# A change to a kernel

A Trainium2 kernel in Tile for eight cores. Each change is traced through the code before it is run; then its result is given, and at the end why.

## The inputs

From the reference program:

~~~python
kernel_name = 'mk_seq_preln_d1_jaxref_r4_847eed'
~~~

The reference program's inputs, by name, type and shape, before any split over the cores:

~~~text
L0_attn_hidden_states: bfloat16 [4, 1024, 512]
L0_attn_attn_norm_w: bfloat16 [512]
L0_attn_q_w: bfloat16 [512, 512]
L0_attn_k_w: bfloat16 [512, 512]
L0_attn_v_w: bfloat16 [512, 1024]
L0_attn_g_w: bfloat16 [512, 1024]
L0_attn_o_w: bfloat16 [1024, 512]
L0_attn_gnorm_w: bfloat16 [128]
L0_attn_mlp_norm_w: bfloat16 [512]
L0_attn_gate_w: bfloat16 [512, 2816]
L0_attn_down_w: bfloat16 [1408, 512]
L0_ffn_w_gate: bfloat16 [512, 2048]
L0_ffn_w_up: bfloat16 [512, 2048]
L0_ffn_w_down: bfloat16 [2048, 512]
~~~

## The kernel

This version passes the check below.

~~~python
import ml_dtypes
import numpy as np
from concourse import bass, mybir
from concourse.libnrt import (
    PhysicalAddress,
    get_dma_mask_from_physical,
    logical_to_physical_core_id,
)
F = mybir.ActivationFunctionType
A = mybir.AluOpType
BF = mybir.dt.bfloat16
F32 = mybir.dt.float32
U16 = mybir.dt.uint16
POOL, SP = mybir.EngineType.Pool, mybir.EngineType.SP
MANUAL = {mybir.EngineType.PE, mybir.EngineType.DVE, mybir.EngineType.Activation}
ORDERED = MANUAL | {POOL}
GROUP = [list(range(8))]
bf16 = ml_dtypes.bfloat16
D, H, DK, DV, T, INTER, FF = 512, 8, 64, 128, 512, 1408, 2048
def input_shard_spec():
    return {"L0_attn_hidden_states": (("core_a", "core_b"), "hbm", None)}
def _peer(arm, r):
    ph = logical_to_physical_core_id(
        arm.logical - arm.logical % 8 + r, arm.node_id_4, trn_type="TRN2"
    )
    return PhysicalAddress.from_phys(ph), get_dma_mask_from_physical(arm.pa.phys, ph)
def _inbound(arm, r):
    ph = logical_to_physical_core_id(
        arm.logical - arm.logical % 8 + r, arm.node_id_4, trn_type="TRN2"
    )
    return bin(get_dma_mask_from_physical(ph, arm.pa.phys)).count("1")
def _tables():
    gamma = 1.0 - 2.0 ** (-5.0 - np.arange(H))
    inv = 1.0 / 10000.0 ** (np.arange(0, DK, 2) / DK)
    p = np.arange(128)
    sgn = np.where(p % 64 < 32, -1.0, 1.0)
    rqs, rks, epss = [], [], []
    for half in range(2):
        t = np.arange(T) + T * half
        ang = t[None, :] * inv[p % 32][:, None]
        cos, sin = np.cos(ang), np.sin(ang) * sgn[:, None]
        rqs.append(np.stack([cos, sin], 1) * DK**-0.5)
        rk = np.zeros((128, 4, 2, T))
        for ft in range(4):
            g = gamma[2 * ft + p // 64][:, None] ** (T - t[None, :].astype(np.float64))
            rk[:, ft, 0] = cos * g
            rk[:, ft, 1] = sin * g
        rks.append(rk)
        ii = (np.arange(4)[None, :] * 128 + p[:, None]).astype(np.float64) + T * half
        split = gamma.reshape(4, 2).T.reshape(H)
        epss.append(1e-6 * split[None, None, :] ** (2.0 * (T - ii[:, :, None])))
    perm = np.zeros((128, 128))
    perm[p, p ^ 32] = 1.0
    caus = (p[None, :] >= p[:, None]).astype(np.float64)
    return (
        np.concatenate(rqs).reshape(256, 1024).astype(bf16),
        np.concatenate(rks).reshape(256, 4096).astype(bf16),
        np.concatenate([np.eye(128), perm, caus], 1).astype(bf16),
        np.concatenate(epss).reshape(256, 32).astype(np.float32),
    )
def kernel(tc, ins, outs):
    nc = tc.nc
    g = {k[3:]: v for k, v in ins.items()}
    x_in, out = g["attn_hidden_states"], outs[0]
    rq_np, rk_np, mats_np, eps_np = _tables()
    rq_d = nc.inline_tensor(rq_np, name="rope_q")
    rk_d = nc.inline_tensor(rk_np, name="rope_k")
    mats_d = nc.inline_tensor(mats_np, name="mats")
    eps_d = nc.inline_tensor(eps_np, name="epst")
    def load(dst, src):
        nc.sync.dma_start(out=dst, in_=src)
    def wview(name):
        return g[name].rearrange("(k p) n -> p k n", p=128)
    with (
        tc.sbuf_pool(name="keep", bufs=1) as kp,
        tc.psum_pool(name="ps", bufs=8) as pp,
    ):
        def psum(dt=F32):
            return pp.tile([128, 512 if dt == F32 else 1024], dt, name="ps", tag="ps")
        warm = kp.tile([128, T], BF, name="warm")
        nc.vector.memset(warm[:], 0.0)
        x = kp.tile([128, 4, D], BF, name="x")
        xs = x_in[0].rearrange("(t p) d -> p t d", p=128)
        mats = kp.tile([128, 384], BF, name="mats_s")
        ident, perm, caus = mats[:, 0:128], mats[:, 128:256], mats[:, 256:384]
        nwa = kp.tile([4, 128], BF, name="nwa")
        nwb = kp.tile([5, 128], BF, name="nwb")
        load(x[:, 0], xs[:, 0])
        load(x[:, 1], xs[:, 1])
        load(mats[:, 0:256], mats_d[:, 0:256])
        load(nwa[:], g["attn_attn_norm_w"].rearrange("(a p) -> a p", p=128))
        epst = kp.tile([128, 4, 8], F32, name="epst_s")
        mhalf = kp.tile([128, 16], F32, name="mhalf")
        nc.vector.memset(mhalf[:], -0.5)
        xp = kp.tile([128, 4, D], F32, name="xp")
        r = kp.tile([128, 4, D], F32, name="r")
        hmT = kp.tile([128, 4, T], BF, name="hmT")
        act = kp.tile([128, 11, T], BF, name="act")
        gate_w = kp.tile([128, 4, 2 * INTER], BF, name="gate_w")
        down_w = kp.tile([128, 11, D], BF, name="down_w")
        wn = kp.tile([128, 16], F32, name="wn")
        V = nc.vector
        ts4 = [slice(t * 128, t * 128 + 128) for t in range(4)]
        def transpose4(dst_ps, src):
            for kt in range(src.shape[-1] // 128):
                nc.tensor.transpose(dst_ps[:, ts(kt)], src[:, ts(kt)], ident)
        def rsqrt(dst, src, eps):
            nc.gpsimd.tensor_scalar(dst, src, eps, None, A.add)
            nc.gpsimd.tensor_tensor(dst, dst, mhalf[:, 0 : dst.shape[-1]], A.pow)
        def ts(i):
            return slice(i * 128, i * 128 + 128)
        def quad(ap_):
            return ap_.rearrange("p (a b) -> p a b", a=4)
        def mlp(ft, lo, hi):
            pg, pu = psum(), psum()
            n = hi - lo
            for dst, off in ((pg, 0), (pu, INTER)):
                for kt in range(4):
                    nc.tensor.matmul(
                        dst[:, 0:n], lhsT=gate_w[:, kt, off + ft * 128 : off + ft * 128 + 128],
                        rhs=hmT[:, kt, lo:hi], start=(kt == 0), stop=(kt == 3),
                    )
            sg = kp.tile([128, T], BF, name="sg", bufs=3)
            nc.scalar.activation(sg[:, 0:n], pg[:, 0:n], F.Silu)
            V.tensor_tensor(act[:, ft, lo:hi], pu[:, 0:n], sg[:, 0:n], A.mult)
        with (
            tc.sbuf_pool(name="attn", bufs=1) as ap,
            tc.manual_schedule(engines=ORDERED),
        ):
            k_w = ap.tile([128, 4, D], BF, name="k_w")
            q_w = ap.tile([128, 4, D], BF, name="q_w")
            v_w = ap.tile([128, 4, 2 * D], BF, name="v_w")
            g_w = ap.tile([128, 4, 2 * D], BF, name="g_w")
            rk = ap.tile([128, 4, 2, T], BF, name="rk")
            rq = ap.tile([128, 2, T], BF, name="rq")
            o_w = ap.tile([128, 8, D], BF, name="o_w")
            load(k_w[:], wview("attn_k_w"))
            load(v_w[:, :, 0:512], wview("attn_v_w")[:, :, 0:512])
            load(x[:, 2], xs[:, 2])
            load(x[:, 3], xs[:, 3])
            load(v_w[:, :, 512:1024], wview("attn_v_w")[:, :, 512:1024])
            load(nwb[0:4, :], g["attn_mlp_norm_w"].rearrange("(a p) -> a p", p=128))
            load(nwb[4:5, :], g["attn_gnorm_w"].rearrange("(a p) -> a p", p=128))
            rows = bass.ds((nc.sync.partition_id() % 2) * 128, 128)
            load(rk[:], rk_d[rows, :].rearrange("p (a b c) -> p a b c", a=4, b=2))
            load(q_w[:], wview("attn_q_w"))
            load(rq[:], rq_d[rows, :].rearrange("p (b c) -> p b c", b=2))
            load(mats[:, 256:384], mats_d[:, 256:384])
            load(g_w[:], wview("attn_g_w"))
            load(epst[:], eps_d[rows, :].rearrange("p (a b) -> p a b", a=4))
            load(o_w[:], wview("attn_o_w"))
            wps = psum()
            def warmup(n, cols):
                for _ in range(n):
                    nc.tensor.matmul(
                        wps[:, 0:cols], lhsT=warm[:, 0:128], rhs=warm[:, 0:cols],
                        start=True, stop=True,
                    )
            mv = ap.tile([128, 4, 2], F32, name="mv")
            sd = ap.tile([128, 4], F32, name="sd")
            rs0 = ap.tile([128, 4], F32, name="rs0")
            r1 = ap.tile([128, 4], F32, name="r1")
            nm = ap.tile([128, 4], F32, name="nm")
            hT3 = ap.tile([128, 3, T], BF, name="hT3")
            hT1 = ap.tile([128, T], BF, name="hT1")
            hT = [hT3[:, k] for k in range(3)] + [hT1[:]]
            sts, xh0 = {}, {}
            def bns(tt):
                sts[tt] = ap.tile([128, 6], F32, name="st", bufs=4)
                V.bn_stats(sts[tt][:], x[:, tt])
            def aggr(tt):
                one = slice(tt, tt + 1)
                V.bn_aggr(mv[:, tt], sts[tt][:])
                V.tensor_scalar(
                    sd[:, one], mv[:, tt, 1:2], 1.0 + 1e-6, 1e-11, A.mult, A.add
                )
                nc.scalar.activation(sd[:, one], sd[:, one], F.Sqrt)
            def normed(tt):
                one = slice(tt, tt + 1)
                V.reciprocal(rs0[:, one], sd[:, one])
                scaled(tt)
            def scaled(tt):
                xh = ap.tile([128, D], BF, name="xh", bufs=4)
                V.tensor_scalar(
                    xh[:], x[:, tt], mv[:, tt, 0:1], rs0[:, tt : tt + 1],
                    A.subtract, A.mult,
                )
                xh0[tt] = xh
            def pool_scale(tt):
                one = slice(tt, tt + 1)
                V.bn_aggr(mv[:, tt], sts[tt][:])
                nc.gpsimd.tensor_scalar(
                    sd[:, one], mv[:, tt, 1:2], 1.0 + 1e-6, 1e-11, A.mult, A.add
                )
                nc.gpsimd.tensor_tensor(rs0[:, one], sd[:, one], mhalf[:, 0:1], A.pow)
            def xtr(tt):
                pt, p1 = psum(BF), psum(BF)
                for kt in range(4):
                    dst = p1[:, 0:128] if kt == 3 else pt[:, ts(kt)]
                    nc.tensor.transpose(dst, xh0[tt][:, ts(kt)], ident)
                xh0[tt] = pt, p1
            def evac(tt):
                pt, p1 = xh0[tt]
                if tt < 2:
                    nc.scalar.activation(
                        hT1[:, ts(tt)], p1[:, 0:128], F.Copy, scale=w1[:, 3:4]
                    )
                else:
                    V.tensor_scalar(hT1[:, ts(tt)], p1[:, 0:128], w1[:, 3:4], None, A.mult)
                V.tensor_tensor(
                    hT3[:, :, ts(tt)], quad(pt[:, 0:512])[:, 0:3],
                    w1[:, 0:3].unsqueeze(2).broadcast_to([128, 3, 128]), A.mult,
                )
            kr = ap.tile([128, 4, T], BF, name="kr")
            qr = ap.tile([128, 4, T], BF, name="qr")
            v = ap.tile([128, 4, 2 * D], BF, name="v")
            gs = ap.tile([128, 4, 2 * D], BF, name="gs")
            raws = {}
            def projmm(w, ft, lo, hi):
                p1 = psum()
                for kt in range(4):
                    nc.tensor.matmul(
                        p1[:, 0 : hi - lo], lhsT=w[:, kt, ts(ft)], rhs=hT[kt][:, lo:hi],
                        start=(kt == 0), stop=(kt == 3),
                    )
                return p1
            def projraw(p1, key, lo, hi):
                if key not in raws:
                    raws[key] = ap.tile([128, T], BF, name="raw", bufs=6)
                nc.scalar.activation(raws[key][:, lo:hi], p1[:, 0 : hi - lo], F.Copy)
            def proj(w, ft, key, lo, hi):
                projraw(projmm(w, ft, lo, hi), key, lo, hi)
            def swap(key, lo=0, hi=T, copy=nc.gpsimd.tensor_copy, blocks=range(4)):
                raw = raws[key]
                if ("s", key) not in raws:
                    raws["s", key] = ap.tile([128, T], BF, name="sw", bufs=5)
                sw = raws["s", key]
                for b in blocks:
                    c = b ^ 1
                    copy(
                        sw[b * 32 : b * 32 + 32, lo:hi], raw[c * 32 : c * 32 + 32, lo:hi]
                    )
            def turn(raw, cs):
                t1 = ap.tile([128, T], BF, name="t1", bufs=6)
                V.tensor_tensor(t1[:], raw[:], cs, A.mult)
                return t1
            def krope(ft):
                key = "k", ft
                t1 = turn(raws.pop(key), rk[:, ft, 0])
                t2 = turn(raws.pop(("s", key)), rk[:, ft, 1])
                V.tensor_tensor(kr[:, ft], t1[:], t2[:], A.add)
            qts = {}
            def qcos(ft):
                qts[ft] = turn(raws.pop(("q", ft)), rq[:, 0])
            def qsin(ft):
                t1 = turn(raws.pop(("s", ("q", ft))), rq[:, 1])
                qts[ft] = qts[ft], t1
            def qadd(ft):
                t1, t2 = qts.pop(ft)
                V.tensor_tensor(qr[:, ft], t1[:], t2[:], A.add)
            def tokproj(w, dst, fn, tt, hf):
                p1 = psum()
                cols = slice(hf * 512, hf * 512 + 512)
                for kt in range(4):
                    nc.tensor.matmul(
                        p1[:], lhsT=hT[kt][:, ts(tt)], rhs=w[:, kt, cols],
                        start=(kt == 0), stop=(kt == 3),
                    )
                nc.scalar.activation(dst[:, tt, cols], p1[:], fn)
            snap = [ap.tile([128, 512], BF, name=f"snap{i}") for i in range(4)]
            recv = ap.tile([128, 512], BF, name="recv")
            nc.gpsimd.memset(recv[:], 0.0)
            kT = ap.tile([128, 4, D], BF, name="kT")
            U = []
            def state(tt):
                U.append(psum())
                for h in range(8):
                    rows = slice(h % 2 * 64, h % 2 * 64 + 64)
                    nc.tensor.matmul(
                        U[tt][rows, ts(h // 2)],
                        lhsT=kT[:, tt, h * 64 : h * 64 + 64], rhs=v[:, tt, ts(h)],
                        start=True, stop=True,
                    )
            def prefix(tt):
                if tt:
                    V.tensor_tensor(snap[tt][:], U[tt][:], snap[tt - 1][:], A.add)
                else:
                    nc.scalar.activation(snap[0][:], U[0][:], F.Copy)
            def ktrans_ft(tt):
                pt = psum(BF)
                for ft in range(4):
                    nc.tensor.transpose(pt[:, ts(ft)], kr[:, ft, ts(tt)], ident)
                if tt < 2:
                    V.tensor_copy(kT[:, tt], pt[:, 0:512])
                else:
                    nc.scalar.activation(kT[:, tt], pt[:, 0:512], F.Copy)
            def gp(i):
                tokproj(g_w, gs, F.Silu, i // 2, i % 2)
            def vp(i):
                tokproj(v_w, v, F.Copy, i // 2, i % 2)
            def kp_(ft, lo, hi):
                proj(k_w, ft, ("k", ft), lo, hi)
            def qp(ft):
                qraw(ft, qmm(ft))
            def qmm(ft):
                return projmm(q_w, ft, 0, T)
            def qraw(ft, p1):
                projraw(p1, ("q", ft), 0, T)
            def shift():
                nc.gpsimd.tensor_tensor(nm[:], mv[:, :, 0], r1[:], A.mult)
                nc.gpsimd.tensor_scalar(nm[:], nm[:], -1.0, None, A.mult)
            def base(c):
                one = slice(c, c + 1)
                nc.scalar.activation(
                    xp[:, c], x[:, c], F.Identity, scale=r1[:, one], bias=nm[:, one]
                )
            bns(0)
            aggr(0)
            warmup(8, 512)
            pw = psum(BF)
            nc.tensor.transpose(pw[:, 0:4], nwa[:], ident[0:4, 0:4])
            w1, w2, wgn = wn[:, 0:4], wn[:, 4:8], wn[:, 8:9]
            warmup(1, 128)
            normed(0)
            xtr(0)
            V.tensor_copy(w1, pw[:, 0:4])
            bns(1)
            evac(0)
            aggr(1)
            normed(1)
            warmup(1, 512)
            for ft in range(4):
                kp_(ft, 0, 128)
            with tc.collective(
                replica_groups=GROUP, shared_outs=[recv[:]], sems=1,
                alternate_barrier_sems=True,
            ) as cc:
                xtr(1)
                evac(1)
                vp(0)
                bns(2)
                pool_scale(2)
                bns(3)
                pool_scale(3)
                scaled(2)
                for ft in range(4):
                    kp_(ft, 128, 256)
                scaled(3)
                for ft in range(3):
                    swap(("k", ft), 0, 256)
                vp(2)
                nc.scalar.activation(sd[:, 2:3], sd[:, 0:1], F.Silu)
                xtr(2)
                evac(2)
                vp(1)
                xtr(3)
                pw2 = psum(BF)
                nc.tensor.transpose(pw2[:, 0:5], nwb[:], ident[0:5, 0:5])
                evac(3)
                V.tensor_copy(wn[:, 4:9], pw2[:, 0:5])
                vp(3)
                for ft in range(4):
                    kp_(ft, 256, 512)
                    if ft < 3:
                        swap(("k", ft), 256, 512)
                swap(("k", 3), copy=nc.scalar.copy)
                vp(4)
                for ft in (0, 1, 3, 2):
                    krope(ft)
                vp(5)
                qp(0)
                swap(("q", 0))
                vp(6)
                vp(7)
                qp(1)
                swap(("q", 1))
                for tt in range(4):
                    ktrans_ft(tt)
                qcos(0)
                qsin(0)
                qp(2)
                swap(("q", 2))
                for tt in range(4):
                    state(tt)
                prefix(0)
                qadd(0)
                qcos(1)
                prefix(1)
                qsin(1)
                prefix(2)
                qadd(1)
                prefix(3)
                qp(3)
                swap(("q", 3), copy=nc.scalar.copy, blocks=(0, 1))
                swap(("q", 3), blocks=(2, 3))
                qcos(2)
                qsin(2)
                qcos(3)
                qadd(2)
                qsin(3)
                qadd(3)
                for arm in tc.SwitchCoreId([POOL], n=128):
                    me = arm.logical % 8
                    if me % 2 == 0:
                        pa, mask = _peer(arm, me + 1)
                        cc.remote_dma(
                            recv[:],
                            snap[3][:],
                            remote_sem=cc.sems[0],
                            pid=pa.pnc, routing_id=pa.rid, dma_engine_mask=mask,
                        )
                    else:
                        cc.wait_entry_barrier(synchronizes=[recv[:]])
                        cc.wait_inc(
                            cc.sems[0], _inbound(arm, me - 1), acquire=[recv[:]]
                        )
            nc.gpsimd.memset(gate_w[:, 0, 0:1], 0.0)
            nc.gpsimd.memset(down_w[:, 0, 0:1], 0.0)
            load(gate_w[:], wview("attn_gate_w"))
            load(down_w[:], wview("attn_down_w"))
            Tc = [recv]
            def carry(c):
                s = ap.tile([128, 512], BF, name=f"Tc{c}")
                nc.gpsimd.tensor_tensor(s[:], snap[c - 1][:], recv[:], A.add)
                Tc.append(s)
            scs, pos, ogs = {}, {}, {}
            scp = {}
            def scores(c, fts=range(4)):
                if 0 in fts:
                    scs[c] = ap.tile([128, 2, 4, 128], BF, name="sc", bufs=4)
                    scp[c] = psum(), psum()
                for u in range(2):
                    rows = slice(u * 64, u * 64 + 64)
                    for i in fts:
                        nc.tensor.matmul(
                            scp[c][u][:, ts(i)], lhsT=kr[rows, i, ts(c)],
                            rhs=qr[rows, i, ts(c)], start=True, stop=True,
                        )
                for u in range(2 if 3 in fts else 0):
                    V.tensor_tensor(
                        scs[c][:, u], quad(scp[c][u][:]),
                        caus.unsqueeze(1).broadcast_to([128, 4, 128]), A.mult,
                    )
            def cross(c, fts=range(4)):
                if 0 in fts:
                    pos[c, 0], pos[c, 1] = psum(), psum()
                for i in fts:
                    for u in range(2):
                        rows = slice(u * 64, u * 64 + 64)
                        nc.tensor.matmul(
                            pos[c, u][:, ts(i)], lhsT=qr[rows, i, ts(c)],
                            rhs=Tc[c][rows, ts(i)],
                            start=(i == 0), stop=False, skip_group_check=True,
                        )
            def attend(c):
                sc = scs.pop(c)
                for u in range(2):
                    for i in range(4):
                        nc.tensor.matmul(
                            pos[c, u][:, ts(i)],
                            lhsT=sc[:, u, i], rhs=v[:, c, ts(2 * i + u)],
                            start=False, stop=True, skip_group_check=True,
                        )
            def squares(c, u):
                ss = ap.tile([128, 4], F32, name="ss", bufs=6)
                rs = ap.tile([128, 4], F32, name="rs", bufs=6)
                for i in range(4):
                    jk = ap.tile([128, 128], BF, name="jk", bufs=2)
                    nc.scalar.activation(
                        jk[:], pos[c, u][:, ts(i)], F.Square, scale=DV**-0.5,
                        accum_out=ss[:, i : i + 1],
                    )
                nc.gpsimd.tensor_tensor(
                    ss[:], ss[:], epst[:, c, u * 4 : u * 4 + 4], A.add
                )
                nc.gpsimd.tensor_tensor(rs[:], ss[:], mhalf[:, 0:4], A.pow)
                rss[c, u] = rs
            rss = {}
            def ogate(c, u):
                if u == 0:
                    ogs[c] = ap.tile([128, 2 * D], BF, name="og", bufs=2)
                rs, p1 = rss.pop((c, u)), pos.pop((c, u))
                for i in range(4):
                    V.scalar_tensor_tensor(
                        ogs[c][:, ts(u * 4 + i)], p1[:, ts(i)], rs[:, i : i + 1],
                        gs[:, c, ts(2 * i + u)], A.mult, A.mult,
                    )
            oTs, ops_, hms = {}, {}, {}
            def otrans(c, us=(0, 1)):
                if c not in oTs:
                    pt = psum(BF)
                    p1 = psum(BF)[:, 0:512] if c == 3 else pt[:, 512:1024]
                    oTs[c] = (pt[:, 0:512], p1), [
                        ap.tile([128, 4, 128], BF, name=f"oT{u}", bufs=3)
                        for u in range(2)
                    ]
                for u in us:
                    transpose4(oTs[c][0][u], ogs[c][:, u * 512 : u * 512 + 512])
            def half(t, u):
                return t[u][:].rearrange("p a b -> p (a b)")
            def oTa(c):
                pts, oT = oTs[c]
                nc.scalar.activation(half(oT, 0), pts[0], F.Copy, scale=wgn)
            def oTb(c):
                pts, oT = oTs[c]
                V.tensor_scalar(half(oT, 1), pts[1], wgn, None, A.mult)
            def oproj(c, us=(0, 1)):
                if 0 in us:
                    ops_[c] = psum()
                for u, i in ((u, i) for u in us for i in range(4)):
                    nc.tensor.matmul(
                        ops_[c][:], lhsT=oTs[c][1][u][:, i], rhs=o_w[:, 2 * i + u],
                        start=(u + i == 0), stop=(u == 1 and i == 3),
                    )
            def resid(c):
                V.tensor_tensor(r[:, c], ops_.pop(c)[:], xp[:, c], A.add)
            def rsq(c):
                jk2 = ap.tile([128, D], BF, name="jk2")
                s2 = ap.tile([128, 3], F32, name="s2", bufs=4)
                nc.scalar.activation(
                    jk2[:], r[:, c], F.Square, scale=D**-0.5, accum_out=s2[:, 0:1]
                )
                rsqrt(s2[:, 1:2], s2[:, 0:1], 1e-6)
                rss[c] = s2
            def hmid(c):
                hm = ap.tile([128, D], BF, name="hm", bufs=2)
                V.tensor_scalar(hm[:], r[:, c], rss.pop(c)[:, 1:2], None, A.mult)
                hms[c] = hm
            def htrans(c):
                pt = psum(BF)
                transpose4(pt, hms.pop(c))
                V.tensor_tensor(
                    hmT[:, :, ts(c)], quad(pt[:, 0:512]),
                    w2.unsqueeze(2).broadcast_to([128, 4, 128]), A.mult,
                )
                nc.gpsimd.tensor_tensor(r[:, c], r[:, c], x[:, c], A.add)
            gp(0)
            gp(1)
            gp(2)
            rsqrt(r1[:], mv[:, :, 1], 1e-5)
            shift()
            base(0)
            carry(1)
            carry(2)
            carry(3)
            for fts in ((0, 1, 2), (3,)):
                scores(0, fts)
                scores(1, fts)
                cross(0, fts)
            gp(3)
            attend(0)
            squares(0, 0)
            squares(0, 1)
            cross(1)
            scores(2)
            attend(1)
            squares(1, 0)
            squares(1, 1)
            gp(4)
            ogate(0, 0)
            gp(5)
            ogate(0, 1)
            gp(6)
            base(1)
            cross(2)
            scores(3)
            otrans(0)
            oTa(0)
            attend(2)
            squares(2, 0)
            squares(2, 1)
            ogate(1, 0)
            oTb(0)
            ogate(1, 1)
            cross(3)
            attend(3)
            squares(3, 0)
            squares(3, 1)
            ogate(2, 0)
            oproj(0)
            otrans(1)
            oTa(1)
            ogate(2, 1)
            oTb(1)
            gp(7)
            resid(0)
            otrans(2)
            oTa(2)
            oTb(2)
            rsq(0)
            ogate(3, 0)
            oproj(1)
            resid(1)
            rsq(1)
            hmid(0)
            oproj(2, [0])
            otrans(3, [0])
            oTa(3)
            base(2)
            ogate(3, 1)
            oproj(2, [1])
            hmid(1)
            otrans(3, [1])
            oTb(3)
            htrans(0)
            oproj(3, [0])
            resid(2)
            htrans(1)
            oproj(3, [1])
            rsq(2)
            base(3)
            hmid(2)
            resid(3)
            rsq(3)
            mlp(0, 0, 256)
            mlp(1, 0, 256)
            htrans(2)
            hmid(3)
            mlp(2, 0, 256)
            mlp(3, 0, 256)
            mlp(4, 0, 256)
            htrans(3)
            for ft in range(5, 11):
                mlp(ft, 0, 256)
            for ft in range(11):
                mlp(ft, 256, 512)
        with (
            tc.sbuf_pool(name="ffn", bufs=1, reuse_waits="tile") as fp,
            tc.manual_schedule(engines=MANUAL),
        ):
            parts = [(0, 0, 512), (1, 0, 512)]
            parts += [(tt, lo, lo + 256) for tt in (2, 3) for lo in (0, 256)]
            every = [
                fp.tile([128, 8, hi - lo], BF, name=f"every{i}")
                for i, (tt, lo, hi) in enumerate(parts)
            ]
            h2T = fp.tile([128, 4, T], BF, name="h2T")
            wg = fp.tile([128, 4, FF], BF, name="wg")
            wu = fp.tile([128, 4, FF], BF, name="wu")
            wd = fp.tile([128, 4, 4, D], BF, name="wd")
            load(wg[:], wview("ffn_w_gate"))
            load(wu[:], wview("ffn_w_up"))
            load(
                wd[:],
                g["ffn_w_down"].rearrange("(b p q) n -> p b q n", p=128, q=4),
            )
            xhs = {}
            def mdown(tt, *mid):
                p1 = psum()
                for ft in range(11):
                    if ft == 4:
                        for fn, arg in mid:
                            fn(arg)
                    nc.tensor.matmul(
                        p1[:], lhsT=act[:, ft, ts(tt)], rhs=down_w[:, ft],
                        start=(ft == 0), stop=(ft == 10),
                    )
                V.tensor_tensor(r[:, tt], p1[:], r[:, tt], A.add)
                st = fp.tile([128, 6], F32, name="st2", bufs=2)
                mv2 = fp.tile([128, 4], F32, name="mv2", bufs=4)
                V.bn_stats(st[:], r[:, tt])
                V.bn_aggr(mv2[:, 0:2], st[:])
                rsqrt(mv2[:, 3:4], mv2[:, 1:2], 1e-5)
                xh = fp.tile([128, D], BF, name="xh2", bufs=2)
                V.tensor_scalar(
                    xh[:], r[:, tt], mv2[:, 0:1], mv2[:, 3:4], A.subtract, A.mult
                )
                xhs[tt] = xh
            def xtrans(tt):
                pt = psum(BF)
                transpose4(pt, xhs.pop(tt))
                nc.scalar.activation(h2T[:, :, ts(tt)], quad(pt[:, 0:512]), F.Copy)
            wgv = wg[:].rearrange("p k (b n q) -> p k b q n", b=4, q=4)
            wuv = wu[:].rearrange("p k (b n q) -> p k b q n", b=4, q=4)
            hhs, hss = {}, {}
            def gateup(gb, q, lo, hi):
                n = hi - lo
                w = 256 // n
                if q == 0:
                    hhs[gb, lo] = (
                        fp.tile([128, 4, 256], BF, name="hh", bufs=3),
                        fp.tile([128, 4, 256], BF, name="a", bufs=3),
                    )
                hh, a = (t_[:, q : q + w, 0:n] for t_ in hhs[gb, lo])
                pg, pu = psum(), psum()
                for dst, wv in ((pg, wgv), (pu, wuv)):
                    for i in range(w):
                        for kt in range(4):
                            nc.tensor.matmul(
                                dst[:, i * n : i * n + n],
                                lhsT=wv[:, kt, gb, q + i], rhs=h2T[:, kt, lo:hi],
                                start=(i == 0 and kt == 0), stop=(kt == 3),
                                skip_group_check=True,
                            )
                sg = kp.tile([128, T], BF, name="sg", bufs=3)
                nc.scalar.activation(sg[:, 0:256], pg[:, 0:256], F.Silu)
                def grp(t_):
                    return t_[:, 0:256].rearrange("p (i t) -> p i t", i=w)
                def mult():
                    V.tensor_tensor(hh, grp(pu), grp(sg), A.mult)
                def mag():
                    nc.scalar.activation(a, hh, F.Abs)
                return mult, mag
            def flip(dst, src):
                nc.scalar.activation(dst, src, F.Copy, scale=-1.0, bias=1.0)
            def sparsify(gb, lo, hi, eng):
                hh, a = hhs.pop((gb, lo))
                n = hi - lo
                sl = slice(0, n)
                def tmp(name, *shape, bufs=2):
                    return fp.tile([128, *shape, 256], BF, name=name, bufs=bufs)[..., sl]
                hs = fp.tile([128, 4, 256], BF, name="hs", bufs=6)
                for tt in range(lo // 128, hi // 128):
                    hss[gb, tt] = hs[:, :, tt * 128 - lo : tt * 128 - lo + 128]
                av = a[:].rearrange("p (i j) t -> p i j t", j=2)[:, :, :, sl]
                mx, mn, g2 = tmp("mx", 2), tmp("mn", 2), tmp("g2", 2, 2)
                dd, D2 = tmp("dd", 2, bufs=1), tmp("D2", 2)
                kpm = tmp("kpm", 2, 2)
                V.tensor_tensor(mx, av[:, :, 0], av[:, :, 1], A.max)
                V.tensor_tensor(mn, av[:, :, 0], av[:, :, 1], A.min)
                V.tensor_tensor(g2[:, :, 1], av[:, :, 0], av[:, :, 1], A.is_ge)
                flip(g2[:, :, 0], g2[:, :, 1])
                yield
                V.tensor_tensor(dd[:, 0], mn[:, 0], mx[:, 1], A.is_ge)
                V.tensor_tensor(dd[:, 1], mn[:, 1], mx[:, 0], A.is_gt)
                V.tensor_tensor(D2, dd, dd[:, ::-1], A.subtract)
                yield
                V.tensor_tensor(
                    kpm, D2.unsqueeze(2).broadcast_to([128, 2, 2, n]), g2, A.is_ge
                )
                yield
                eng.tensor_tensor(
                    hs[:, :, sl], hh[:, :, sl], kpm.rearrange("p i j t -> p (i j) t"),
                    A.mult,
                )
            def sparsify_last(gb, lo, hi):
                hh, a = (t_[:, :, 0 : hi - lo] for t_ in hhs[gb, lo])
                n = hi - lo
                def tmp(name, *shape, bufs=2):
                    return fp.tile([128, *shape, 256], BF, name=name, bufs=bufs)[..., 0:n]
                hs = hss[gb, lo // 128] = tmp("hs", 4, bufs=6)
                mx, mn, g2 = tmp("mx", 2), tmp("mn", 2), tmp("g2", 2, 2)
                dd, D2 = tmp("dd", 2, bufs=1), tmp("D2", 2)
                kpm = tmp("kpm", 2, 2)
                def comp(dst, i, op):
                    V.tensor_tensor(dst, a[:, 2 * i], a[:, 2 * i + 1], op)
                def compare(i):
                    comp(mx[:, i], i, A.max)
                    comp(mn[:, i], i, A.min)
                    comp(g2[:, i, 1], i, A.is_ge)
                    flip(g2[:, i, 0], g2[:, i, 1])
                compare(0)
                yield
                V.tensor_scalar(
                    a[:, 2:4].bitcast(U16), hh[:, 2:4].bitcast(U16), 0x7FFF, None,
                    A.bitwise_and,
                )
                compare(1)
                V.tensor_tensor(dd[:, 0], mn[:, 0], mx[:, 1], A.is_ge)
                V.tensor_tensor(dd[:, 1], mn[:, 1], mx[:, 0], A.is_gt)
                V.tensor_tensor(D2, dd, dd[:, ::-1], A.subtract)
                for i in range(2):
                    V.tensor_tensor(
                        kpm[:, i], D2[:, i].unsqueeze(1).broadcast_to([128, 2, n]),
                        g2[:, i], A.is_ge,
                    )
                for i in range(2):
                    pr = slice(2 * i, 2 * i + 2)
                    V.tensor_tensor(hs[:, pr], hh[:, pr], kpm[:, i], A.mult)
            pd = {}
            def down(gb, tt, halves=((0, 512),)):
                for lo, hi in halves:
                    key = tt, lo
                    if key not in pd:
                        pd[key] = psum()
                    for q in range(4):
                        nc.tensor.matmul(
                            pd[key][:, 0 : hi - lo],
                            lhsT=hss[gb, tt][:, q], rhs=wd[:, gb, q, lo:hi],
                            start=(gb == 0 and q == 0), stop=(gb == 3 and q == 3),
                            skip_group_check=True,
                        )
            mdown(0)
            mdown(1)
            mdown(2)
            mdown(3, (xtrans, 0), (xtrans, 1))
            mags = []
            def flush():
                while mags:
                    mags.pop()()
            def unit(gb, lo, hi, sparse, after=None, dense=0, eng=V, lag=False):
                steps = iter(sparse or ())
                for q in range(0, 4, 256 // (hi - lo)):
                    mult, mag = gateup(gb, q, lo, hi)
                    if dense != 2:
                        next(steps, None)
                    mult()
                    flush()
                    mags.append(mag)
                    if dense:
                        for _ in range(dense % 2 + dense // 2 * 2):
                            next(steps, None)
                    for fn, *args in (after or {}).get(q, ()):
                        fn(*args)
                if not lag:
                    flush()
                return sparsify(gb, lo, hi, eng)
            def finish(cc, i):
                tt, lo, hi = parts[i]
                ob = every[i][:, 0]
                acc = pd[tt, lo][:, 0 : hi - lo]
                if i == 3:
                    nc.scalar.activation(ob, acc, F.Copy)
                elif i > 3:
                    V.tensor_tensor(ob, acc, r[:, tt, lo:hi], A.add)
                else:
                    raw = fp.tile([128, 512], F32, name="raw", bufs=2)[:, 0 : hi - lo]
                    nc.scalar.activation(raw, acc, F.Copy)
                    nc.gpsimd.tensor_tensor(ob, raw, r[:, tt, lo:hi], A.add)
                for arm in tc.SwitchCoreId([POOL, SP], n=128):
                    me = arm.logical % 8
                    if me:
                        pa, mask = _peer(arm, 0)
                        cc.remote_dma(
                            every[i][:, me], ob, remote_sem=cc.sems[i],
                            pid=pa.pnc, routing_id=pa.rid, dma_engine_mask=mask,
                            local_sem=cc.sems[6],
                        )
                    else:
                        if i == 0:
                            cc.wait_entry_barrier(synchronizes=[])
                        cc.wait_inc(
                            cc.sems[i], sum(_inbound(arm, q) for q in range(1, 8)),
                            acquire=[every[i][:]],
                        )
                        nc.sync.dma_start(
                            out=out.rearrange("b (s c p) d -> p (b s) c d", s=2, p=128)[
                                :, :, tt, lo:hi
                            ],
                            in_=every[i][:],
                        )
            sp = unit(0, 0, 256, None)
            for e in every:
                nc.gpsimd.memset(e[:], 0.0)
            rb = fp.tile([128, 256], BF, name="rb")
            nc.gpsimd.tensor_copy(rb[:], r[:, 2, 256:512])
            xtrans(2)
            xtrans(3)
            with tc.collective(
                replica_groups=GROUP, shared_outs=[e[:] for e in every], sems=7,
                alternate_barrier_sems=True,
            ) as cc:
                def pair(gb, tt):
                    return {1: [(down, gb, tt)], 3: [(down, gb, tt + 1)]}
                sp = unit(1, 0, 256, sp)
                sp = unit(2, 0, 256, sp, pair(0, 0))
                sp = unit(3, 0, 256, sp, pair(1, 0))
                kw = dict(dense=1)
                sp = unit(0, 256, 384, sp, {2: [(down, 2, 0)]}, **kw)
                sp = unit(1, 256, 384, sp, {2: [(down, 2, 1)]}, **kw)
                cuts = [c[1:] for c in parts[4:]]
                sp = unit(2, 256, 384, sp, {2: [(down, 3, 0)]}, **kw)
                sp = unit(3, 256, 384, sp, {0: [(finish, cc, 0)], 2: [(down, 3, 1)]}, **kw)
                sp = unit(
                    0, 384, 512, sp, {0: [(finish, cc, 1)], 2: [(down, 0, 2, cuts)]}, **kw
                )
                sp = unit(1, 384, 512, sp, {2: [(down, 1, 2, cuts)]}, **kw)
                sp = unit(
                    2, 384, 512, sp, {2: [(down, 2, 2, cuts)]}, eng=nc.gpsimd, **kw
                )
                mult, mag = gateup(3, 0, 384, 512)
                last = sparsify_last(3, 384, 512)
                next(sp)
                mult()
                mag()
                next(sp)
                next(sp)
                mult, _ = gateup(3, 2, 384, 512)
                down(3, 2, cuts)
                nc.tensor.matmul(
                    pd[2, 256][:, 0:256], lhsT=ident, rhs=rb[:],
                    start=False, stop=True, skip_group_check=True,
                )
                finish(cc, 2)
                next(sp, None)
                next(last)
                mult()
                finish(cc, 3)
                down(0, 3, cuts)
                down(1, 3, cuts)
                for _ in last:
                    pass
                for i, cut in enumerate(cuts):
                    down(2, 3, [cut])
                    down(3, 3, [cut])
                    finish(cc, 4 + i)
                for arm in tc.SwitchCoreId([POOL], n=128):
                    if arm.logical % 8:
                        _, mask = _peer(arm, 0)
                        cc.wait_inc(
                            cc.sems[6], bin(mask).count("1") * len(parts),
                            acquire_for_writing=[e[:, 0] for e in every],
                            block_collective=True,
                        )
~~~

## The check

Each version is built for the chip and then run in the instruction-level simulator with its race detector on. The run must end, and the outputs must be finite and agree with the reference within bounds. A version can fail by a data race, a semaphore race, a deadlock, NaN or inf, wrong values, a read of memory that it has not written, or a refusal by the build. The simulator fills memory that was never written with NaN and refuses most reads of bytes that still belong to an earlier tile. Tile gives a tile its slot at its first write; tiles of one tag take their slots in the order in which the code first writes them, while other ready work may be reordered; a deadlock over slots is found when the kernel is built.

## Change 1, to the kernel above

~~~diff
--- before.py
+++ after.py
@@ -85,7 +85,8 @@
         ident, perm, caus = mats[:, 0:128], mats[:, 128:256], mats[:, 256:384]
         nwa = kp.tile([4, 128], BF, name="nwa")
         nwb = kp.tile([5, 128], BF, name="nwb")
-        load(x[:, 0], xs[:, 0])
+        load(x[:, 0, 0:256], xs[:, 0, 0:256])
+        load(x[:, 0, 256:512], xs[:, 0, 256:512])
         load(x[:, 1], xs[:, 1])
         load(mats[:, 0:256], mats_d[:, 0:256])
         load(nwa[:], g["attn_attn_norm_w"].rearrange("(a p) -> a p", p=128))
@@ -157,24 +158,27 @@
                         start=True, stop=True,
                     )
             mv = ap.tile([128, 4, 2], F32, name="mv")
+            tiny = ap.tile([128, 1], F32, name="tiny")
+            V.memset(tiny[:], 1e-11)
             sd = ap.tile([128, 4], F32, name="sd")
             rs0 = ap.tile([128, 4], F32, name="rs0")
             r1 = ap.tile([128, 4], F32, name="r1")
             nm = ap.tile([128, 4], F32, name="nm")
-            hT3 = ap.tile([128, 3, T], BF, name="hT3")
-            hT1 = ap.tile([128, T], BF, name="hT1")
-            hT = [hT3[:, k] for k in range(3)] + [hT1[:]]
+            hT2 = ap.tile([128, 2, T], BF, name="hT2")
+            hTs = [ap.tile([128, T], BF, name=f"hT{k}") for k in (2, 3)]
+            hT = [hT2[:, k] for k in range(2)] + [t_[:] for t_ in hTs]
             sts, xh0 = {}, {}
             def bns(tt):
-                sts[tt] = ap.tile([128, 6], F32, name="st", bufs=4)
-                V.bn_stats(sts[tt][:], x[:, tt])
+                n = 2 if tt == 0 else 1
+                sts[tt] = ap.tile([128, n, 6], F32, name=f"st{tt}")
+                for i in range(n):
+                    V.bn_stats(sts[tt][:, i], x[:, tt, i * D // n : (i + 1) * D // n])
             def aggr(tt):
                 one = slice(tt, tt + 1)
                 V.bn_aggr(mv[:, tt], sts[tt][:])
-                V.tensor_scalar(
-                    sd[:, one], mv[:, tt, 1:2], 1.0 + 1e-6, 1e-11, A.mult, A.add
-                )
-                nc.scalar.activation(sd[:, one], sd[:, one], F.Sqrt)
+                nc.scalar.activation(
+                    sd[:, one], mv[:, tt, 1:2], F.Sqrt, scale=1.0 + 1e-6, bias=tiny[:]
+                )
             def normed(tt):
                 one = slice(tt, tt + 1)
                 V.reciprocal(rs0[:, one], sd[:, one])
@@ -196,21 +200,21 @@
             def xtr(tt):
                 pt, p1 = psum(BF), psum(BF)
                 for kt in range(4):
-                    dst = p1[:, 0:128] if kt == 3 else pt[:, ts(kt)]
+                    dst = (pt, p1)[kt // 2][:, ts(kt % 2)]
                     nc.tensor.transpose(dst, xh0[tt][:, ts(kt)], ident)
                 xh0[tt] = pt, p1
             def evac(tt):
                 pt, p1 = xh0[tt]
-                if tt < 2:
-                    nc.scalar.activation(
-                        hT1[:, ts(tt)], p1[:, 0:128], F.Copy, scale=w1[:, 3:4]
-                    )
-                else:
-                    V.tensor_scalar(hT1[:, ts(tt)], p1[:, 0:128], w1[:, 3:4], None, A.mult)
                 V.tensor_tensor(
-                    hT3[:, :, ts(tt)], quad(pt[:, 0:512])[:, 0:3],
-                    w1[:, 0:3].unsqueeze(2).broadcast_to([128, 3, 128]), A.mult,
-                )
+                    hT2[:, :, ts(tt)], pt[:, 0:256].rearrange("p (a b) -> p a b", a=2),
+                    w1[:, 0:2].unsqueeze(2).broadcast_to([128, 2, 128]), A.mult,
+                )
+                for k in range(2):
+                    dst, src, w = hTs[k][:, ts(tt)], p1[:, ts(k)], w1[:, k + 2 : k + 3]
+                    if tt < 2:
+                        nc.scalar.activation(dst, src, F.Copy, scale=w)
+                    else:
+                        V.tensor_scalar(dst, src, w, None, A.mult)
             kr = ap.tile([128, 4, T], BF, name="kr")
             qr = ap.tile([128, 4, T], BF, name="qr")
             v = ap.tile([128, 4, 2 * D], BF, name="v")
~~~

### Trace

1. The diff, in order.
 - `load(x[:, 0], ...)` becomes two loads, columns 0:256 and 256:512 of `x[:, 0]`.
 - `tiny`, a [128, 1] F32 tile of `ap`, is new, with a `V.memset` to 1e-11.
 - `hT3` [128, 3, T] and `hT1` [128, T] go. In come `hT2` [128, 2, T], named "hT2", and the list `hTs`, named `f"hT{k}"` for k in (2, 3). `hT` is rebuilt from them.
 - `bns` makes its tile under `f"st{tt}"` with shape [128, n, 6], n = 2 for tt = 0 and 1 otherwise, and runs `bn_stats` n times.
 - `aggr` folds the scale and addend into the Sqrt activation with `bias=tiny[:]`.
 - `xtr` and `evac` split the four transposes two and two over `pt` and `p1`, and `evac` orders the DVE product first, then two copies.

2. Split load. The halves are [128, 256] BF each, and the two together cover all 512 columns of token tile 0. `bns(0)` reads `x[:, 0, 0:256]`, then 256:512, and `scaled(0)` reads all 512. `x` is a pool tile, so each read gets its wait on the load that wrote those bytes. No byte of `x[:, 0]` is left unwritten.

3. Statistics. For tt = 0, n = 2: i = 0 reads `0 * 512 // 2 : 1 * 512 // 2` = 0:256, i = 1 reads 256:512; they write `sts[0][:, 0]` and `sts[0][:, 1]`, six values each. For tt = 3, n = 1: the slice is 0:512 into `[:, 0]`. Does `bn_aggr` see unwritten statistics? It reads `sts[tt][:]`, which is 12 values for tt = 0, all written, and 6 for the others, all written. Equal-sized halves (256 and 256) aggregate to the mean and variance of 512. The four names st0 to st3 give four slots of one, where the old code had one name with `bufs=4`; no tile displaces another. That closes the statistics.

4. `tiny`. Who writes it before `aggr(0)`? `V.memset(tiny[:], 1e-11)` stands before `bns(0)` and covers the only column. The ACT instruction reads it as a [128, 1] pointer bias, which the Trainium skill's ScalarE page describes as fused before the lookup: sqrt(var * (1 + 1e-6) + 1e-11). This is the same value as the old DVE operation gave up to rounding. Input and output are both SBUF F32. It is legal, and ordered by the tile dependency across DVE and ACT.

5. `xtr`. kt = 0, 1 go to `pt[:, 0:128]`, `pt[:, 128:256]`; kt = 2, 3 go to `p1[:, 0:128]`, `p1[:, 128:256]`. `evac` reads `pt[:, 0:256]` as [128, 2, 128] and `p1[:, ts(0)]`, `p1[:, ts(1)]`: the same columns, all written. Could ACT and DVE collide in a bank? Each `psum` tile is a bank of its own; for tt < 2 DVE touches `pt` and ACT touches `p1`, and for tt >= 2 DVE does both. The transposes do not accumulate across one another, so sharing a bank loses nothing. `w1[:, k + 2 : k + 3]` is column 2 then 3, matching kt = 2 and 3.

6. `hT` indexing. `hT[0]`, `hT[1]` are the two planes of `hT2`; `hT[2]`, `hT[3]` are `hTs[0]`, `hTs[1]`. Contents match the order of the weights' `kt`. The index arithmetic is right; the tiles behind it still need a slot check.

7. Slots. The `attn` pool has `bufs=1`, so each tag has a single slot unless `bufs` is given. What tag do these tiles get? The code shows that the name serves as tag when none is given: in `tmp`, the tile is returned directly without any variable, and `name` alone separates "mx", "mn", "g2"; `sg` is made under one name in two functions with `bufs=3`. The names here are:
 - `hT2 = ap.tile([128, 2, T], BF, name="hT2")`
 - `hTs` with k = 2: `ap.tile([128, T], BF, name=f"hT{k}")`, which is "hT2" again
 - `hTs` with k = 3: "hT3"

 So `hT2` and `hTs[0]` are two tiles of one tag with one slot, sized to the larger. The old names "hT3" and "hT1" were distinct.

8. Does any lifetime let them share it? First writes in code order are in `evac(0)`: the DVE `tensor_tensor` writes `hT2[:, :, 0:128]`, taking the slot. Next, for k = 0, ACT writes `hTs[0][:, 0:128]`, the first write of the second tile. It must wait until the first tile is released, and the release depends on every accessor of `hT2`.

9. Accessors of `hT2`: the writes of `evac(0)` to `evac(3)`, and the kt = 0 and kt = 1 matmuls of every `projmm` and `tokproj`, through `gp(7)` late in the attention section. The first trip is `kp_(0, 0, 128)`: PE issues kt = 0 and kt = 1 on `hT2`, then kt = 2 on `hT[2]`, which is `hTs[0]`. That kt = 2 matmul needs the ACT write. The ACT write needs the slot. The slot needs, among others, the kt = 0 matmul of `kp_(1, 0, 128)`, which stands behind the kt = 2 matmul in PE's order, and PE is in `ORDERED`. The chain closes on itself: PE kt = 2 waits for ACT, ACT waits for the release, the release waits for PE instructions behind kt = 2.

10. Could reordering escape? `tc.manual_schedule(engines=ORDERED)` holds PE, DVE, ACT and Pool in code order, so the later readers of `hT2` cannot be moved ahead. `evac(1)`'s DVE write into `hT2` adds another accessor that comes after the blocked ACT write, fed by `xtr(1)`, which on PE also stands behind the first `kp_` calls. No order satisfies it.

11. Remaining places. Total space does not grow: 2 + 1 + 1 planes of T against 3 + 1, plus a few small tiles. PSUM tile count per `xtr` stays two. Semaphores, collectives and remote transfers are not touched.

12. Weighing. The arithmetic, the banks and the new ACT operand hold. The duplicate name "hT2" in a pool of one slot per tag makes a wait that can never be met, certain on every schedule, and it arises while slots are allocated. The forecast is a deadlock over slots, found when the kernel is built, before any value is computed.

Verdict before the run: it deadlocks (chance of passing: 4 in 100).

### Result

The version deadlocked.

~~~text
concourse.bass_interp.DeadlockException: Deadlock detected!
Tile hT2_158 (needed by I-200, InstActivation from kernel.py::215) is waiting for a slot of tag 'hT2' (without tag= or offset=, a tile's tag is its name) of pool 'attn' (bufs=1); all of that tag's slots are held by hT2_157.
If the tiles on a line above must be live at the same time, raise bufs= for their tag or give some of them another tag.
Core 0, ins I-201, InstActivation from kernel.py::215 deadlocked waiting for instruction I-200, InstActivation from kernel.py::215 to start in instruction I-201
Core 0, ins I-203, InstActivation from kernel.py::179 deadlocked waiting for instruction I-201, InstActivation from kernel.py::215 to start in instruction I-203
Core 0, ins I-204, InstReciprocal from kernel.py::184 deadlocked waiting for instruction I-203, InstActivation from kernel.py::179 to complete in instruction I-204
Core 0, ins I-206, InstTensorScalarPtr from kernel.py::188 deadlocked waiting for instruction I-204, InstReciprocal from kernel.py::184 to complete in instruction I-206
Core 0, ins I-211, InstMatmult from kernel.py::226 deadlocked waiting for instruction I-200, InstActivation from kernel.py::215 to complete in instruction I-211
Core 0, ins I-212, InstMatmult from kernel.py::226 deadlocked waiting for instruction I-201, InstActivation from kernel.py::215 to complete in instruction I-212
Core 0, ins I-212, InstMatmult from kernel.py::226 deadlocked waiting for instruction I-211, InstMatmult from kernel.py::226 to start in instruction I-212
Core 0, ins I-214, InstActivation from kernel.py::234 deadlocked waiting for instruction I-212, InstMatmult from kernel.py::226 to complete in instruction I-214
Core 0, ins I-214, InstActivation from kernel.py::234 deadlocked waiting for instruction I-203, InstActivation from kernel.py::179 to start in instruction I-214
Core 0, ins I-216, InstMatmult from kernel.py::226 deadlocked waiting for instruction I-212, Ins
~~~

## Trying a fix

Steps 7 to 9 already found this fault. The message's tile hT2_158, needed by I-200, is `hTs[0]`, named by `f"hT{k}"` at k = 2; hT2_157, holding the only slot of tag 'hT2', is the two-plane tile. A repair has to give the two tiles distinct names.

~~~diff
--- before.py
+++ after.py
@@ -165,5 +165,5 @@
             r1 = ap.tile([128, 4], F32, name="r1")
             nm = ap.tile([128, 4], F32, name="nm")
-            hT2 = ap.tile([128, 2, T], BF, name="hT2")
+            hT2 = ap.tile([128, 2, T], BF, name="hT01")
             hTs = [ap.tile([128, T], BF, name=f"hT{k}") for k in (2, 3)]
             hT = [hT2[:, k] for k in range(2)] + [t_[:] for t_ in hTs]
~~~

The tags become hT01, hT2 and hT3, each with one tile in its one slot, so the activation at I-200 no longer waits for a release. The planes total four of T, as in the passing kernel; the tag hT2 shrinks to one plane. What remains is a second fault hidden behind the deadlock, in the two-part statistics, the Sqrt bias or the new evacuation. Steps 3 to 6 hold on recount, so that risk is small. Chance of passing: 92 in 100.

The patched version passed the check.

The run confirms that distinct names clear the deadlock and that no second fault stood behind it in the check; the patched version was not run on a chip. The patch cures the fault: each of the three tiles gets a slot of its own, with no added order and no part of the change given up. The price is one more plane of T than the failing version's tags reserved. The f-string that names `hTs` could be mended instead. Distinct names are not the only repair, as the try has it: the message also offers a higher `bufs=` for the tag, and a separate `tag=` would leave the names alone. The change's other hunks passed together, so none is proven alone.

## Why change 1 failed

The deciding rule is that a tile made without `tag=` or `offset=` takes its name as its tag, and that tiles of one tag share its `bufs` slots. The message states the first half; `bufs=1` on the pool `attn` makes the shared slot a single one. Before the change the two tiles were named "hT3" and "hT1", so each had its own slot and the projections could read both at once.

On a chip. The build stops while the instructions are being ordered, so no program exists and nothing reaches a chip.

The trace in hindsight. The forecast was right. Step 7 decided it by expanding the f-string at k = 2, and steps 8 to 10 followed the cycle; the message prints the slot wait and the matmul's wait, and the leg from the release back to the matmuls follows from the code. Step 11 counts 2 + 1 + 1 planes although, by step 7, the shared tag leaves slots of 2 + 1. Step 7 inferred from `tmp` and `sg` that the name serves as tag; the message says so outright. The patched version keeps the split load, the two-part statistics, the `tiny` bias and the two-and-two transposes, so the simulator run supports the closings of steps 2 to 6, taken together.

To carry over. When a change adds tiles with formatted names to a pool, expand every name and compare it with the pool's other names and tags. If more tiles of one tag must be live together than the tag has `bufs`, the later one waits for a slot that the earlier ones cannot give up.
